# A change to a kernel

A Trainium2 kernel in raw Bass. Each change is traced through the code before it is run; then its result is given, and at the end why.

## The inputs

The reference program's inputs, by name, type and shape:

~~~text
x: float32 [12500, 64]
src: int32 [212500]
dst: int32 [212500]
edge_attr_16: float32 [212500, 16]
L0_gnn_enc_W: float32 [64, 64]
L0_gnn_enc_b: float32 [64]
L0_gnn_msg_W1: float32 [3, 144, 64]
L0_gnn_msg_b1: float32 [3, 64]
L0_gnn_msg_W2: float32 [3, 64, 64]
L0_gnn_msg_b2: float32 [3, 64]
L0_gnn_gru_Wih: float32 [3, 64, 192]
L0_gnn_gru_Whh: float32 [3, 64, 192]
L0_gnn_gru_bih: float32 [3, 192]
L0_gnn_gru_bhh: float32 [3, 192]
L0_gnn_ro_W1: float32 [64, 64]
L0_gnn_ro_b1: float32 [64]
L0_gnn_ro_W2: float32 [64, 64]
L0_gnn_ro_b2: float32 [64]
~~~

## The kernel

This version passes the check below. Parts that the changes do not touch are left out, as marked.

~~~python
import concourse.bass as bass
from concourse import mybir
from contextlib import ExitStack
F32 = mybir.dt.float32
BF16 = mybir.dt.bfloat16
I32 = mybir.dt.int32
U32 = mybir.dt.uint32
ALU = mybir.AluOpType
ACT = mybir.ActivationFunctionType
AX = mybir.AxisListType
LAYERS = 3
HID = 64
EDGE_DIM = 16
NODES = 12500
EDGES = 212500
EDGE_TILES = 8
STEP = EDGE_TILES * 128
STEPS = -(-EDGES // STEP)
WINDOW = 96
KEDGE = WINDOW + 1 + EDGE_DIM
GROUP = 4
GROUPS = STEPS // GROUP
BLOCKS = 2
RUN = EDGE_TILES // BLOCKS
PAIR = 2 * HID
HOT = WINDOW + 2
LOADS = 16 * (1 + GROUP)
LOOP_STEPS = 8
LOOPS = STEPS // LOOP_STEPS
CHUNK = 468
CPART = CHUNK // 4
CHUNKS = -(-NODES // CHUNK)
LOOPED = CHUNKS - 1
HALF = LOOP_STEPS // 2
NPAD = CHUNKS * CHUNK
NWIN = NPAD + WINDOW
MAX_PASSES = NODES // WINDOW + 1
LAST_NODES = NODES - (CHUNKS - 1) * CHUNK
LAST_PARTS = -(-LAST_NODES // 8) * 2
NLAST = (CHUNKS - 1) * CHUNK + LAST_PARTS * 4
GATHER_SLOTS = LOOP_STEPS
LAST_EDGES = EDGES - (STEPS - 1) * STEP
LAST_TILES = -(-LAST_EDGES // 128)
LAST_ROWS = LAST_EDGES - (LAST_TILES - 1) * 128
assert STEPS == GROUP * GROUPS and LAST_TILES == RUN + 1
SHORT = 16 * (EDGE_TILES - LAST_TILES)
CREDIT = GATHER_SLOTS
ROW_SLOTS = 4
PAIRS = CHUNKS // 2
X_PIECES = [(0, 1), (1, 4), (4, 9), (9, 14)]
ENC_PAIRS = PAIRS + 1
RANGES_AFTER = 10
WEIGHTS = 16
ONES = 6
assert CHUNKS == 2 * PAIRS + 1 and LOOPED == LOOPS
GRU_OPS = 6
NORM_OPS = 9
EPS = 1e-5
def build(nc, io):
    with ExitStack() as ctx:
        def sb(name, shape, dt=F32):
            return ctx.enter_context(nc.sbuf_tensor(name, shape, dt))
        def sem(name):
            return ctx.enter_context(nc.semaphore(name))
        p_tab = [nc.dram_tensor(f"p_tab{l}", [NPAD, HID], F32).ap() for l in range(LAYERS)]
        q_tab = [nc.dram_tensor(f"q_tab{l}", [NWIN, HID], F32).ap() for l in range(LAYERS)]
        rel_tab = nc.dram_tensor("rel_tab", [STEPS // 2, 2 * BLOCKS * 128], F32).ap()
        ident = sb("ident", [128, 128], BF16)
        zeros = sb("zeros", [128, CHUNK])
        iota_i = sb("iota_i", [128, HOT], I32)
        iota_f = sb("iota_f", [128, HOT])
# ... lines 72 to 91 left out
        bias_in = sb("bias_in", [HID, LAYERS])
# ... lines 93 to 100 left out
        masks = rel[:].rearrange("p s t -> p (s t)").bitcast(BF16).rearrange("p (b j g) -> p b j g", j=2, g=RUN)
# ... lines 102 to 116 left out
        state = sb("state", [128, NWIN])
# ... lines 118 to 124 left out
        hot_all = [sb(f"hot{s}", [128, GROUP * BLOCKS, HOT]) for s in range(2)]
# ... lines 126 to 135 left out
        both = pre_all[:].rearrange("p s g f -> p (s g f)")
# ... lines 137 to 146 left out
        zr = sb("zr", [128, CHUNK])
        n_hi = sb("n_hi", [128, CHUNK])
        zdiff = sb("zdiff", [128, CHUNK])
# ... lines 150 to 152 left out
        rn, npre, diff = n_hi[0:HID, :], zdiff[0:HID, :], h_next[0:HID, :]
# ... lines 154 to 157 left out
        x_rows = sb("x_rows", [CPART, 4, HID])
        y = sb("y", [CPART, 4, HID])
        yc = sb("yc", [CPART, 4, HID])
        ysq = sb("ysq", [CPART, 4, HID])
        ysum = sb("ysum", [CPART, 4])
        ymean = sb("ymean", [CPART, 4])
# ... lines 164 to 168 left out
        bank = [ctx.enter_context(nc.psum_tensor(f"bank{i}", [128, 512], F32)) for i in range(5)]
        iota_ps = bank[0][:, 0:WINDOW]
        sum_ps = bank[1]
        zr_ps, n_ps, pq_ps = bank[2], bank[3], bank[4]
        hott_ps = ctx.enter_context(nc.psum_tensor("hott_ps", [128, STEP], BF16))
        pre_ps = [ctx.enter_context(nc.psum_tensor(f"pre_ps{s}", [128, EDGE_TILES, HID], F32)) for s in range(2)]
        edge_ps = [pre_ps[s].rearrange("p g f -> p (g f)") for s in range(2)]
        low_ps, high_ps = (edge_ps[s][:, 0:STEPS] for s in range(2))
        apart_ps = hott_ps[:].bitcast(F32)[:, 0:1]
        node_ps = [bank[0][:, 0:BLOCKS * PAIR], hott_ps[:].bitcast(F32)[:, 0:BLOCKS * PAIR]]
        fold_ps = sum_ps[:, 0:WINDOW]
        count_ps = sum_ps[0:33, 128:128 + WINDOW + 1]
        consts = sem("consts")
        dst_in = sem("dst_in")
        steps_in = sem("steps_in")
        weights_in = sem("weights_in")
        extremes = sem("extremes")
        reduced = sem("reduced")
        ranges_ps = sem("ranges_ps")
        setup = sem("setup")
        vw_ps = sem("vw_ps")
# ... lines 190 to 207 left out
        hot_t_made = sem("hot_t_made")
        mixed = sem("mixed")
        with_edge = sem("with_edge")
        joined = sem("joined")
        masked = sem("masked")
        folded = sem("folded")
        spread_out = sem("spread_out")
        kept = sem("kept")
        counted = sem("counted")
        enc_in = sem("enc_in")
        x_in = [sem(f"x_in{q}") for q in range(len(X_PIECES))]
        w1_ps = sem("w1_ps")
        w1_sb = sem("w1_sb")
        enc_projected = sem("enc_projected")
        enc_staged = sem("enc_staged")
        stored = [sem(f"stored{s}") for s in range(2)]
        idx_in = [sem(f"idx_in{h}") for h in range(2)]
        edge_in = [sem(f"edge_in{s}") for s in range(2)]
        pace = sem("pace")
# ... lines 227 to 245 left out
        gru = sem("gru")
        n_ready = sem("n_ready")
# ... lines 248 to 254 left out
        norm = sem("norm")
        sd_ready = sem("sd_ready")
        out_done = sem("out_done")
        def done(k):
            return k + (CREDIT + 1)
        def slot_free(k, slots=2):
            return k + (CREDIT + 1 - slots)
        def single_free(k):
            return k + CREDIT
        def arrivals(k, s, each, slots=2):
            return (k - s) * (each // slots) + each
        def cols(c):
            return bass.ds(c * CHUNK, CHUNK)
        def before(l, c):
            return c + l * CHUNKS
        def stored_before(l, c):
            return 32 * (c + CHUNKS * l + ENC_PAIRS // 2)
        def all_stored(eng, l):
            eng.wait_ge(stored[0], 32 * (CHUNKS * l + ENC_PAIRS // 2))
            if l == 0:
                eng.wait_ge(stored[1], 32 * (ENC_PAIRS // 2))
        def enc_rows(table, i):
            rows = table.rearrange("(c p j) f -> p c (j f)", p=CPART, j=4)
            return rows[:, i::ENC_PAIRS]
        def settle(eng):
            eng.sem_inc(pace, 1)
        def load_flags(eng):
            eng.wait_ge(windows, 1)
            return (eng.value_load(flags[0:1, 0:1], min_val=1, max_val=MAX_PASSES),
                    eng.value_load(flags[0:1, 1:2], min_val=0, max_val=STEPS + MAX_PASSES))
        def run_slow(eng, l, passes, lead=None, front=None, back=None, trail=None, chunk_begin=None,
# ... lines 286 to 288 left out
            def part(what, i, k, g, j):
                if what:
                    n = i * LOOP_STEPS + j
                    what(l, n, k + n, (g[0] + n, g[1]), j % GATHER_SLOTS)
            def round_of_steps(i, k, g, first=False, final=False):
                for j in range(LOOP_STEPS):
                    if j + 2 < LOOP_STEPS or not final:
                        part(lead, i, k, g, j + 2)
                    if j + 1 < LOOP_STEPS or not final:
                        part(front, i, k, g, j + 1)
                    if j or not first:
                        part(trail, i, k, g, j - 1)
                    part(back, i, k, g, j)
# ... lines 302 to 323 left out
        def chunk_stages(m):
            i, j = m // LOOP_STEPS, m % LOOP_STEPS
            if i == 0:
                return []
            if i < LOOPS - 1:
                return [(i - 1, j)]
            return [(i - 1 + j // HALF, 2 * (j % HALF)), (i - 1 + j // HALF, 2 * (j % HALF) + 1)]
        def last_of(l, c):
            return l * STEPS + (8 * c + 7 if c < LOOPS - 1 else STEPS - HALF - 1 if c == LOOPS - 1 else STEPS - 1)
        def group_bases(eng, kind, g):
            return nc.values_load_multi_w_load_instructions(
                base_i[0:1, GROUP * g:GROUP * (g + 1)], engines=(kind,), min_val=0, max_val=NODES,
                skip_runtime_bounds_check_because="base_i is a destination, at most NODES")[1]
        def parts(c):
            return LAST_PARTS if isinstance(c, int) and c == CHUNKS - 1 else CPART
        def chunk_rows(table, c, n=CPART):
            rows = table.rearrange("(c p j) f -> c p j f", p=CPART, j=4)
            return rows[bass.ds(c, 1), 0:n].rearrange("o p j f -> (o p) j f")
        enc_ps_of = [(sum_ps, zr_ps), (n_ps, pq_ps)]
        def pq_view(ps, n=CPART):
            return ps[0:n, :].rearrange("p (j t f) -> p j t f", j=4, t=2)
# ... lines 345 to 370 left out
            def lead(l, m, k, g, s):
                if s % HALF == 0:
                    h = s // HALF
                    sp.wait_ge(added, done(k) - (HALF + 1))
                    settle(sp)
                    sp.dma_start(idx[h][:], io["src"][:, bass.ds(m, HALF), :]).then_inc(idx_in[h], 16)
            def front(l, m, k, g, s):
                s = s % 2
                if isinstance(m, int) and m == 0:
                    all_stored(sp, l)
                sp.wait_ge(combined, slot_free(k))
                settle(sp)
                sp.dma_start(pick[s][WINDOW + 1:KEDGE, :].rearrange("f (t p) -> f t p", p=128),
                             io["edge_k"][bass.ds(m, 1)].rearrange("o (t f) p -> f (o t) p", f=EDGE_DIM)).then_inc(edge_in[s], 16)
                base = sp.value_load(base_i[0:1, bass.ds(m, 1)], min_val=0, max_val=NODES)
                sp.dma_start(source[0:WINDOW, l, s, :], q_tab[l][bass.ds(base, WINDOW), :]).then_inc(edge_in[s], 16)
            def end_pass(l, w, k):
                sp.sem_inc(pass_read, 1)
                sp.wait_ge(windows, (passes + 1) * l + w + 2)
                settle(sp)
            def end_passes(l):
                sp.wait_ge(windows, (passes + 1) * (l + 1) + 1)
                settle(sp)
            def chunk_begin(l, c):
                pass
            def chunk_stage(l, j, c, last):
                if l == LAYERS - 1 and j == 2:
                    sp.wait_ge(norm, c * NORM_OPS + 1)
                    settle(sp)
                    sp.dma_start(x_rows[0:parts(c)], chunk_rows(io["x_pad"], c, parts(c))).then_inc(xr_in, 16)
# ... lines 401 to 403 left out
            def group_inputs(n, g):
                if n >= 2:
                    sp.wait_ge(mixed, GROUP * (n - 1))
                sp.dma_start(attrs[n % 2], io["edge_k"][GROUP * g:GROUP * (g + 1)].rearrange("s q p -> q s p")).then_inc(edges_in[n % 2], 16)
                wide = GROUP * BLOCKS * 128
                row = rel_tab.rearrange("p e -> (p e)")[wide * g:wide * (g + 1)]
                sp.dma_start(hot_rows[n % 2][0:WINDOW, :], row.unsqueeze(0).to_broadcast([WINDOW, wide])).then_inc(rows_in[n % 2], 16)
            def group_windows(l, n, g):
                bases = group_bases(sp, mybir.EngineType.SP, g)
                for j in range(GROUP):
                    here = q_tab[l][bass.ds(bases[j], WINDOW), :]
                    pairs = bass.AP(here.tensor, here.offset, [[HID, WINDOW], [1, PAIR]])
                    sp.dma_start(windows_sb[0:WINDOW, GROUP * (n % 2) + j, :], pairs).then_inc(edges_in[n % 2], 16)
            def fast_rows(c):
                if c:
                    sp.wait_ge(norm, (c - 1) * NORM_OPS + 1)
                sp.dma_start(x_rows[0:parts(c)], chunk_rows(io["x_pad"], c, parts(c))).then_inc(xr_in, 16)
# ... lines 421 to 476 left out
            def lead(l, m, k, g, s):
                h = s // HALF
                if s % HALF == 0:
                    pool.wait_ge(idx_in[h], arrivals(k, s, 16, LOOP_STEPS))
                pool.wait_ge(added, slot_free(k, GATHER_SLOTS))
                settle(pool)
                short = isinstance(m, int) and m == STEPS - 1
                for t in range(LAST_TILES if short else EDGE_TILES):
                    rows = LAST_ROWS if short and t == LAST_TILES - 1 else 128
                    pool.indirect_dma_start(
                        out=p_src[s][0:rows, t, :], out_offset=None, in_=p_tab[l][0:NODES, :],
                        in_offset=bass.IndirectOffsetOnAxis(ap=idx[h][0:rows, s % HALF, t:t + 1], axis=0)).then_inc(gathered[s], 16)
            def end_pass(l, w, k):
                pool.wait_ge(added, done(k))
                settle(pool)
                each = 16 * EDGE_TILES * STEPS // GATHER_SLOTS
                pool.inc_swdge_sem(gathered, [each] * (GATHER_SLOTS - 1) + [each - SHORT], mode="sub")
                pool.sem_inc(pass_read, 1)
# ... lines 495 to 552 left out
            def lead(l, m, k, g, s):
                s = s % 2
                pe.wait_ge(hot_t_ready, done(k))
                pe.wait_ge(pick_ready, single_free(k))
                for g in range(EDGE_TILES):
                    last = nc.tensor.transpose(hott_ps[0:WINDOW, g * 128:(g + 1) * 128], hot_t[s][:, g, :], ident[:])
                last.then_inc(flipped, 1)
            def front(l, m, k, g, s):
                s = s % 2
                pe.wait_ge(pick_ready, done(k))
                pe.wait_ge(edge_in[s], arrivals(k, s, 32))
                pe.wait_ge(added, slot_free(k))
                for g in range(EDGE_TILES):
                    last = nc.tensor.matmul(pre_ps[s][:, g, :], pick[s][0:KEDGE, g * 128:(g + 1) * 128],
                                            source[0:KEDGE, l, s, :], start=True, stop=True)
                last.then_inc(combined, 1)
            def back(l, m, k, g, s):
                s = s % 2
                pe.wait_ge(hot_ready, done(k))
                pe.wait_ge(msg_ready, done(k))
                pe.wait_ge(summed, single_free(k))
                for g in range(EDGE_TILES):
                    last = nc.tensor.matmul(sum_ps[0:HID + 1, 0:WINDOW], msg[s][:, g, :], hot[s][:, g, :],
                                            start=(g == 0), stop=(g == EDGE_TILES - 1))
                last.then_inc(scattered, 1)
            def chunk_begin(l, c):
                n, w = before(l, c), 4 * parts(c)
                pe.wait_ge(chunk_h_in, n + 1)
                if l == LAYERS - 1:
                    pe.wait_ge(hid_ready, c + 1)
                if l == 0:
                    settle(pe)
                    nc.tensor.matmul(n_ps[HID:128, 0:w], enc_w[HID:128, :], chunk[HID:128, 0:w],
                                     start=True, stop=True).then_inc(enc_ps, 1)
                    pe.wait_ge(enc_h, c + 1)
                for ps, g in ((zr_ps, 0), (n_ps, 2 * HID)):
                    nc.tensor.matmul(ps[:, 0:w], gate_w[HID:128, l, g:g + 128], chunk[HID:128, 0:w], start=True, stop=False)
# ... lines 590 to 630 left out
            def spread_step(k):
                l, n, s = k // STEPS, k // GROUP, k % GROUP
                pe.wait_ge(folded, k + 1)
                if l == 0:
                    parts_of = [(b, j) for b in range(BLOCKS) for j in range(2)]
                    for b, j in parts_of:
                        nc.tensor.matmul(count_ps, counts[n % 2][:, (s * BLOCKS + b) * 2 + j, :], hot_ones[n % 2][:, s * BLOCKS + b, 1 - j:HOT - j],
                                         start=(b + j == 0), stop=(b + j == 2))
                for b in range(BLOCKS):
                    last = nc.tensor.matmul(fold_ps, folds[:, b, :], hot_all[n % 2][:, s * BLOCKS + b, 1:WINDOW + 1],
                                            start=(b == 0), stop=(b == BLOCKS - 1))
                last.then_inc(spread_out, 1)
            def fast_chunk(l, c, j):
                n, w, here = before(l, c), 4 * parts(c), slice(c * CHUNK, c * CHUNK + 4 * parts(c))
                if j == 0:
                    if l == 0:
                        nc.tensor.matmul(n_ps[HID:128, 0:w], enc_w[HID:128, :], state[HID:128, here], start=True, stop=True).then_inc(enc_ps, 1)
                        pe.wait_ge(enc_h, c + 1)
                    pe.wait_ge(chunk_in, n + 1)
                    for ps, g in ((zr_ps, 0), (n_ps, 2 * HID)):
                        nc.tensor.matmul(ps[:, 0:w], gate_w[:, l, g:g + 128], state[:, here], start=True, stop=False)
                        end = nc.tensor.matmul(ps[:, 0:w], sum_w[:, l, g:g + 128], chunk_sum[:, 0:w], start=False, stop=True)
                    end.then_inc(gates_ps, 1)
                if j == 3:
                    pe.wait_ge(gru, GRU_OPS * (n + 1))
                    if l < LAYERS - 1:
                        hn = state[:, here].rearrange("q (p j) -> q j p", j=4)
                        for q in range(4):
                            end = nc.tensor.matmul(pq_ps[0:parts(c), q * PAIR:(q + 1) * PAIR], hn[HID:128, q, :],
                                                   w1_nodes[HID:128, l + 1, :], start=True, stop=True)
                        end.then_inc(projected, 1)
                    else:
                        nc.tensor.matmul(zr_ps[0:HID, 0:w], ro_w1[HID:128, :], state[HID:128, here],
                                         start=True, stop=True).then_inc(hid_ps, 1)
                if j == 4 and l == LAYERS - 1:
                    pe.wait_ge(hid_ready, c + 1)
                    hv = hid[:, 0:w].rearrange("q (p j) -> q j p", j=4)
                    for q in range(4):
                        end = nc.tensor.matmul(pq_ps[0:parts(c), q * HID:(q + 1) * HID], hv[:, q, :], ro_w2b[:],
                                               start=True, stop=True)
                    end.then_inc(y_ps, 1)
# ... lines 672 to 698 left out
        def _(act):
# ... lines 700 to 705 left out
            for i in range(ENC_PAIRS):
# ... lines 707 to 712 left out
                last.then_inc(enc_staged, 1)
            act.dma_start(state[HID:128, 0:NPAD], io["x_t"]).then_inc(state_in, 16)
            act.wait_ge(setup, 1)
            for l in range(LAYERS):
                act.wait_ge(vw_ps, l + 1)
                nc.scalar.copy(sum_w[:, l, 0:3 * HID], zr_ps[:, 0:3 * HID])
                nc.scalar.copy(gate_w[WINDOW - HID:HID, l, 0:3 * HID], n_ps[WINDOW - HID:HID, 0:3 * HID])
                nc.scalar.copy(count_w[HID:HID + 1, l, :], n_ps[HID:HID + 1, 0:3 * HID]).then_inc(vw_sb, 1)
            passes, slow = load_flags(act)
            act.wait_ge(cleared, ONES)
            act.wait_ge(bias_ready, 1)
            act.wait_ge(state_in, 16)
            def lead(l, m, k, g, s):
                s = s % 2
                act.wait_ge(flipped, done(k))
                act.wait_ge(combined, slot_free(k))
                nc.scalar.copy(pick[s][0:WINDOW, :], hott_ps[0:WINDOW, :]).then_inc(pick_ready, 1)
            def back(l, m, k, g, s):
                s = s % 2
                act.wait_ge(added, done(k))
                act.wait_ge(scattered, slot_free(k))
                nc.scalar.activation(msg[s][:, :, 0:HID], pre[s][:], ACT.Relu).then_inc(msg_ready, 1)
            def chunk_begin(l, c):
                n, w = before(l, c), 4 * parts(c)
                act.wait_ge(gru, n * GRU_OPS + 1)
                if l:
                    act.wait_ge(h_kept, CHUNKS * l + 1)
                settle(act)
                nc.scalar.copy(chunk[HID:128, 0:w], state[HID:128, bass.ds(c * CHUNK, w)]).then_inc(chunk_h_in, 1)
            def chunk_stage(l, j, c, last):
                n, w = before(l, c), 4 * parts(c)
                if j == 0:
                    act.wait_ge(summed, done(last))
                    settle(act)
                    nc.scalar.copy(chunk_sum[0:HID + 1, 0:w], sums[0:HID + 1, bass.ds(c * CHUNK, w)]).then_inc(chunk_in, 1)
                if j == 1:
                    act.wait_ge(gates_ps, n + 1)
                    nc.scalar.activation(zr[:, 0:w], zr_ps[:, 0:w], ACT.Sigmoid, bias=bias_zr[:, l:l + 1]).then_inc(zr_ready, 1)
                if j == 2:
                    act.wait_ge(gru, GRU_OPS * n + 4)
                    nc.scalar.activation(n_hi[HID:128, 0:w], npre[:, 0:w], ACT.Tanh, bias=bias_in[:, l:l + 1]).then_inc(n_ready, 1)
                if j == 3 and l < LAYERS - 1:
                    act.wait_ge(gru, GRU_OPS * (n + 1) + 1)
                    settle(act)
                    nc.scalar.copy(state[HID:128, bass.ds(c * CHUNK, w)], h_next[HID:128, 0:w]).then_inc(h_kept, 1)
                if j == 4 and l < LAYERS - 1:
                    act.wait_ge(projected, n + 2)
                    act.wait_ge(stored[0], stored_before(l, c))
                    nc.scalar.copy(stage[0:parts(c)].rearrange("p t j f -> p j t f"), pq_view(pq_ps, parts(c))).then_inc(staged, 1)
                    act.wait_ge(staged, n + 2)
                    act.dma_start(chunk_rows(p_tab[l + 1], c, parts(c)), stage[0:parts(c), 0]).then_inc(stored[0], 16)
                    act.dma_start(chunk_rows(q_tab[l + 1][0:NPAD, :], c, parts(c)), stage[0:parts(c), 1]).then_inc(stored[0], 16)
                if j == 4 and l == LAYERS - 1:
                    act.wait_ge(hid_ps, c + 2)
                    act.wait_ge(norm, c * NORM_OPS + 1)
                    nc.scalar.activation(hid[0:HID, 0:w], zr_ps[0:HID, 0:w], ACT.Relu, bias=ro_b1[:]).then_inc(hid_ready, 1)
                if j == 6 and l == LAYERS - 1:
                    act.wait_ge(norm, c * NORM_OPS + 8)
# ... lines 771 to 780 left out
            def fast_chunk(l, c, j):
                n, w, at = before(l, c), 4 * parts(c), c * CHUNK
                if j == 0:
                    act.wait_ge(kept, last_of(l, c) + 1)
                    nc.scalar.copy(chunk_sum[0:HID, 0:w], sums[0:HID, at + 1:at + 1 + w])
                    nc.scalar.copy(chunk_sum[HID:128, 0:w], sums[HID:128, at:at + w]).then_inc(chunk_in, 1)
                if j == 1:
                    act.wait_ge(gates_ps, n + 1)
                    nc.scalar.activation(zr[:, 0:w], zr_ps[:, 0:w], ACT.Sigmoid, bias=bias_zr[:, l:l + 1]).then_inc(zr_ready, 1)
                if j == 2:
                    act.wait_ge(gru, GRU_OPS * n + 3)
                    nc.scalar.activation(n_hi[HID:128, 0:w], npre[:, 0:w], ACT.Tanh, bias=bias_in[:, l:l + 1]).then_inc(n_ready, 1)
                if j == 4 and l < LAYERS - 1:
                    act.wait_ge(projected, n + 1)
                    act.wait_ge(stored[0], stored_before(l, c))
                    nc.scalar.copy(stage[0:parts(c)].rearrange("p t j f -> p j t f"), pq_view(pq_ps, parts(c))).then_inc(staged, 1)
                    act.wait_ge(staged, n + 1)
                    act.dma_start(chunk_rows(p_tab[l + 1], c, parts(c)), stage[0:parts(c), 0]).then_inc(stored[0], 16)
                    act.dma_start(chunk_rows(q_tab[l + 1][0:NPAD, :], c, parts(c)), stage[0:parts(c), 1]).then_inc(stored[0], 16)
                if j == 4 and l == LAYERS - 1:
                    act.wait_ge(hid_ps, c + 1)
                    nc.scalar.activation(hid[0:HID, 0:w], zr_ps[0:HID, 0:w], ACT.Relu, bias=ro_b1[:]).then_inc(hid_ready, 1)
                if j == 6 and l == LAYERS - 1:
                    act.wait_ge(norm, c * NORM_OPS + 7)
                    nc.scalar.activation(sd[0:parts(c)], veps[0:parts(c)], ACT.Sqrt).then_inc(sd_ready, 1)
                if j == 7 and l == LAYERS - 1:
                    act.wait_ge(norm, (c + 1) * NORM_OPS)
                    if c == CHUNKS - 1:
                        whole = LAST_NODES // 64 * 16
                        rows = io["out"][c * CHUNK:NODES, :].rearrange("(p j) f -> p j f", j=4)
                        act.dma_start(rows[0:whole], y_out[0:whole]).then_inc(out_done, 16)
                        act.dma_start(rows[whole:], y_out[whole:LAST_NODES // 4]).then_inc(out_done, 16)
                    else:
                        act.dma_start(chunk_rows(io["out"][0:(CHUNKS - 1) * CHUNK, :], c), y_out[:]).then_inc(out_done, 16)
            with act.If(slow == 0):
                act.wait_ge(enc_bias, 2)
                for l in range(LAYERS):
                    if l:
                        act.wait_ge(mixed, l * STEPS)
                    row = source[WINDOW:WINDOW + 1, l].rearrange("o t f -> o (t f)").unsqueeze(1)
                    nc.scalar.copy(windows_sb[WINDOW:WINDOW + 1], row.to_broadcast([1, 2 * GROUP, PAIR])).then_inc(bias_rows, 1)
                    for m in range(STEPS):
                        for c, j in chunk_stages(m):
                            fast_chunk(l, c, j)
                    for j in range(LOOP_STEPS):
                        fast_chunk(l, LOOPED, j)
                act.wait_ge(out_done, 16 * (CHUNKS + 1))
            with act.Else():
                for credit in (pick_ready, msg_ready):
                    act.sem_inc(credit, CREDIT)
                for credit in (staged, h_kept, hid_ready):
                    act.sem_inc(credit, 1)
                act.sem_inc(out_done, 16)
                act.wait_ge(vw_sb, LAYERS)
                nc.scalar.copy(sum_w[HID:HID + 1, :, 0:3 * HID], count_w[HID:HID + 1]).then_inc(vw_sb, 1)
                for l in range(LAYERS):
                    run_slow(act, l, passes, lead, None, back, None, chunk_begin, chunk_stage)
                act.wait_ge(out_done, 16 * (CHUNKS + 2))
        @block.vector
        def _(dve):
# ... lines 841 to 846 left out
            nc.vector.memset(units, 1.0)
            nc.vector.memset(sums[:, ENC_PAIRS * CHUNK:], 0.0).then_inc(sums_clear, 1)
            dve.wait_ge(consts, 2)
            dve.wait_ge(steps_in, 16)
            nc.vector.tensor_reduce(low_high[:, 0, :], dst_steps, AX.X, ALU.min)
            nc.vector.tensor_reduce(low_high[:, 1, :], dst_steps, AX.X, ALU.max).then_inc(extremes, 1)
            dve.wait_ge(extremes, 1)
            steps_on = ident[0:STEPS // 2, 0:STEPS // 2].unsqueeze(2).to_broadcast([STEPS // 2, STEPS // 2, 2])
# ... lines 855 to 860 left out
            nc.vector.tensor_tensor(masks[:, :, 1, :], runs, runs[:, :, 0:1].to_broadcast([128, STEPS * BLOCKS, RUN]),
                                    ALU.subtract).then_inc(prepared, 1)
            dve.wait_ge(first_in, 16)
            nc.vector.tensor_tensor(first_rel.rearrange("p (j e) -> p j e", j=2), first_i.rearrange("p (j e) -> p j e", j=2),
                                    low_high[:, 0, :].unsqueeze(2).to_broadcast([STEPS // 2, 2, BLOCKS * 128]), ALU.subtract).then_inc(first_done, 1)
            dve.wait_ge(prepared, 1)
            whole = masks[:, 0:STEPS * BLOCKS - 1, 1, :]
            nc.vector.tensor_reduce(far[:], whole, AX.XY, ALU.max)
            nc.vector.tensor_reduce(near[:], whole, AX.XY, ALU.min).then_inc(prepared, 1)
            dve.wait_ge(prepared, 2)
            nc.vector.tensor_scalar(apart[:], far[:], 1.0, None, ALU.is_gt)
# ... lines 872 to 875 left out
            def link(op):
                chain[0] += 1
                op.then_inc(setup, 1)
                dve.wait_ge(setup, chain[0])
# ... lines 880 to 913 left out
            def rel_of(m):
                return rel[:, bass.ds(m, 1), :].rearrange("p o g -> p (o g)").unsqueeze(2).to_broadcast([128, EDGE_TILES, WINDOW])
            node = iota_ps.unsqueeze(1).to_broadcast([128, EDGE_TILES, WINDOW])
            def lead(l, m, k, g, s):
                s = s % 2
                dve.wait_ge(flipped, slot_free(k))
                nc.vector.tensor_tensor(hot_t[s][:], rel_of(m), node, ALU.is_equal).then_inc(hot_t_ready, 1)
            def front(l, m, k, g, s):
                s = s % 2
                dve.wait_ge(scattered, slot_free(k))
                nc.vector.tensor_tensor(hot[s][:], rel_of(m), node, ALU.is_equal).then_inc(hot_ready, 1)
            def back(l, m, k, g, s):
                r, s = s, s % 2
                g, shorts = g
                if isinstance(m, int) and m == STEPS - 1:
                    shorts += 1
                landed = arrivals(g, r, 16 * EDGE_TILES, GATHER_SLOTS)
                dve.wait_ge(gathered[r], landed - SHORT * shorts if r == GATHER_SLOTS - 1 else landed)
                dve.wait_ge(combined, done(k))
                dve.wait_ge(msg_ready, slot_free(k))
                nc.vector.tensor_tensor(pre[s][:], pre_ps[s][:], p_src[r][:], ALU.add).then_inc(added, 1)
            def trail(l, m, k, g, s):
                base = dve.value_load(base_i[0:1, bass.ds(m, 1)], min_val=0, max_val=NODES)
                dve.wait_ge(scattered, done(k))
                dve.wait_ge(summed, single_free(k))
                here = bass.ds(base, WINDOW)
                nc.vector.tensor_tensor(sums[0:HID + 1, here], sum_ps[0:HID + 1, 0:WINDOW], sums[0:HID + 1, here],
                                        ALU.add).then_inc(summed, 1)
            def end_pass(l, w, k):
                dve.wait_ge(hot_ready, done(k))
                dve.wait_ge(pass_read, (passes * l + w + 1) * 2)
                nc.vector.tensor_scalar(rel[:], rel[:], float(-WINDOW), None, ALU.add)
                nc.vector.tensor_scalar(start_f[:], start_f[:], float(WINDOW), None, ALU.add).then_inc(window_step, 1)
                dve.wait_ge(window_step, (passes + 1) * l + w + 1)
                nc.vector.tensor_scalar(base_i[:], start_f[:], float(NODES), None, ALU.min).then_inc(windows, 1)
                dve.wait_ge(windows, (passes + 1) * l + w + 2)
                settle(dve)
            def end_passes(l):
                nc.vector.tensor_tensor(rel[:], dst_i[:], base_all[:].unsqueeze(2).to_broadcast([128, STEPS, EDGE_TILES]), ALU.subtract)
                nc.vector.tensor_copy(start_f[:], base_f).then_inc(window_step, 1)
                nc.vector.tensor_scalar(base_i[:], base_f, float(NODES), None, ALU.min).then_inc(windows, 1)
                dve.wait_ge(windows, (passes + 1) * (l + 1) + 1)
                settle(dve)
            def chunk_begin(l, c):
                w = 4 * parts(c)
                if l == 0:
                    dve.wait_ge(enc_ps, c + 1)
                    nc.vector.tensor_scalar(chunk[HID:128, 0:w], n_ps[HID:128, 0:w], enc_b[HID:128, :], None,
                                            ALU.add).then_inc(enc_h, 1)
            def chunk_stage(l, j, c, last):
                n, w = before(l, c), 4 * parts(c)
                g0 = GRU_OPS * n + 1
                if j == 1:
                    dve.wait_ge(chunk_in, n + 1)
                    dve.wait_ge(summed, done(last))
                    nc.vector.tensor_copy(sums[0:HID + 1, bass.ds(c * CHUNK, w)], zeros[0:HID + 1, 0:w]).then_inc(gru, 1)
                    dve.wait_ge(zr_ready, n + 1)
                    nc.vector.scalar_tensor_tensor(rn[:, 0:w], n_ps[HID:128, 0:w], bias_hn[HID:128, l:l + 1], zr[HID:128, 0:w],
                                                   ALU.add, ALU.mult).then_inc(gru, 1)
                    dve.wait_ge(gru, g0 + 2)
                    nc.vector.tensor_tensor(npre[:, 0:w], n_ps[0:HID, 0:w], rn[:, 0:w], ALU.add).then_inc(gru, 1)
                if j == 2:
                    dve.wait_ge(n_ready, n + 1)
                    nc.vector.tensor_tensor(diff[:, 0:w], chunk[HID:128, 0:w], n_hi[HID:128, 0:w], ALU.subtract).then_inc(gru, 1)
                    dve.wait_ge(gru, g0 + 4)
                    nc.vector.tensor_tensor(zdiff[HID:128, 0:w], zr[0:HID, 0:w], diff[:, 0:w], ALU.mult).then_inc(gru, 1)
                    dve.wait_ge(gru, g0 + 5)
                    if l < LAYERS - 1:
                        dve.wait_ge(projected, n + 1)
                        dve.wait_ge(h_kept, n + 1)
                    else:
                        dve.wait_ge(hid_ps, c + 1)
                    nc.vector.tensor_tensor(h_next[HID:128, 0:w], n_hi[HID:128, 0:w], zdiff[HID:128, 0:w], ALU.add).then_inc(gru, 1)
                if j == 5 and l == LAYERS - 1:
                    n0, p = c * NORM_OPS + 1, parts(c)
                    dve.wait_ge(y_ps, c + 1)
                    dve.wait_ge(xr_in, c * 16 + 16)
                    nc.vector.tensor_tensor(y[0:p], pq_ps[0:p, 0:4 * HID].rearrange("p (j f) -> p j f", j=4), x_rows[0:p], ALU.add).then_inc(norm, 1)
                    dve.wait_ge(norm, n0 + 1)
                    nc.vector.tensor_reduce(ysum[0:p], y[0:p], AX.X, ALU.add).then_inc(norm, 1)
                    dve.wait_ge(norm, n0 + 2)
                    nc.vector.tensor_scalar(ymean[0:p], ysum[0:p], 1.0 / HID, None, ALU.mult).then_inc(norm, 1)
                    dve.wait_ge(norm, n0 + 3)
                    nc.vector.tensor_tensor(yc[0:p], y[0:p], ymean[0:p].unsqueeze(2).to_broadcast([p, 4, HID]), ALU.subtract).then_inc(norm, 1)
                    dve.wait_ge(norm, n0 + 4)
                    nc.vector.tensor_tensor(ysq[0:p], yc[0:p], yc[0:p], ALU.mult).then_inc(norm, 1)
                    dve.wait_ge(norm, n0 + 5)
                    nc.vector.tensor_reduce(vsum[0:p], ysq[0:p], AX.X, ALU.add).then_inc(norm, 1)
                    dve.wait_ge(norm, n0 + 6)
                    nc.vector.tensor_scalar(veps[0:p], vsum[0:p], 1.0 / HID, EPS, ALU.mult, ALU.add).then_inc(norm, 1)
                if j == 6 and l == LAYERS - 1:
                    n0, p = c * NORM_OPS + 1, parts(c)
                    dve.wait_ge(sd_ready, c + 1)
                    nc.vector.reciprocal(rstd[0:p], sd[0:p]).then_inc(norm, 1)
                    dve.wait_ge(norm, n0 + 8)
                    dve.wait_ge(out_done, c * 16 + 16)
                    nc.vector.tensor_tensor(y_out[0:p], yc[0:p], rstd[0:p].unsqueeze(2).to_broadcast([p, 4, HID]), ALU.mult).then_inc(norm, 1)
            def make_hot(n):
                g = n % GROUPS
                first = rel_first[:, GROUP * g:GROUP * (g + 1), :].rearrange("p s b -> p (s b)").unsqueeze(2).to_broadcast([128, GROUP * BLOCKS, HOT])
                nc.vector.tensor_tensor(hot_all[n % 2][:], first, iota_f[:].unsqueeze(1).to_broadcast([128, GROUP * BLOCKS, HOT]), ALU.is_equal)
                if n < GROUPS:
                    runs = masks[:, GROUP * BLOCKS * g:GROUP * BLOCKS * (g + 1)].rearrange("p b j g -> p (b j) g")
                    nc.vector.tensor_reduce(run_counts[:], runs, AX.X, ALU.add).then_inc(counted, 1)
                    dve.wait_ge(counted, n + 1)
                    nc.vector.tensor_copy(counts[n % 2][:, :, 32], run_counts[:])
            def make_hot_t(n):
                rows = hot_rows[n % 2][0:WINDOW, :]
                dve.wait_ge(rows_in[n % 2], 16 * (n // 2 + 1))
                nc.vector.tensor_scalar(rows, rows, row_f[0:WINDOW, 0:1], None, ALU.is_equal).then_inc(hot_t_made, 1)
            def landed(k):
                m, l = k % STEPS, k // STEPS
                full = l * (STEPS // ROW_SLOTS) + m // ROW_SLOTS + 1
                short = l + (m == STEPS - 1) if m % ROW_SLOTS == (STEPS - 1) % ROW_SLOTS else 0
                return 16 * (EDGE_TILES * full - (EDGE_TILES - LAST_TILES) * short)
            def edge_sums(k):
                m, r = k % STEPS, k % ROW_SLOTS
                rows = p_src[r].rearrange("p t f -> p (t f)")
                dve.wait_ge(gathered[r], landed(k))
                dve.wait_ge(mixed, k + 1)
                nc.vector.tensor_tensor(rows, edge_ps[k % 2], rows, ALU.add).then_inc(with_edge, 1)
                five = [128, BLOCKS, 2, RUN, HID]
                dve.wait_ge(with_edge, k + 1)
                nc.vector.tensor_tensor(
                    both.rearrange("p (f b j g) -> p b j g f", b=BLOCKS, j=2, g=RUN),
                    rows.rearrange("p (b g f) -> p b g f", b=BLOCKS, g=RUN).unsqueeze(2).to_broadcast(five),
                    node_ps[k % 2].rearrange("p (b j f) -> p b j f", b=BLOCKS, j=2).unsqueeze(3).to_broadcast(five), ALU.add).then_inc(joined, 1)
                dve.wait_ge(joined, k + 1)
                runs = both.rearrange("p (f e) -> p f e", f=HID)
                edge_masks = masks[:, BLOCKS * m:BLOCKS * (m + 1)].rearrange("p b j g -> p (b j g)").unsqueeze(1).to_broadcast([128, HID, 2 * EDGE_TILES])
                nc.vector.scalar_tensor_tensor(runs, runs, 0.0, edge_masks, ALU.max, ALU.mult).then_inc(masked, 1)
            def fold(k):
                dve.wait_ge(masked, k + 1)
                nc.vector.tensor_reduce(folds[:].rearrange("p b (j f) -> p (b j) f", j=2), both.rearrange("p (f e g) -> p e f g", g=RUN, f=HID),
                                        AX.X, ALU.add).then_inc(folded, 1)
            def keep(k, base):
                dve.wait_ge(spread_out, k + 1)
                if k < STEPS:
                    here = bass.ds(base, WINDOW + 1)
                    nc.vector.tensor_tensor(state[32:33, here], count_ps[32:33, :], state[32:33, here], ALU.add)
                here = bass.ds(base + 1, WINDOW)
                nc.vector.tensor_tensor(sums[:, here], fold_ps, sums[:, here], ALU.add).then_inc(kept, 1)
            def fast_chunk(l, c, j):
                n, w, here = before(l, c), 4 * parts(c), slice(c * CHUNK, c * CHUNK + 4 * parts(c))
                g0 = GRU_OPS * n
                if j == 0 and l == 0:
                    dve.wait_ge(enc_ps, c + 1)
                    nc.vector.tensor_scalar(state[HID:128, here], n_ps[HID:128, 0:w], enc_b[HID:128, :], None,
                                            ALU.add).then_inc(enc_h, 1)
                if j == 1:
                    dve.wait_ge(chunk_in, n + 1)
                    nc.vector.memset(sums[:, c * CHUNK:c * CHUNK + (w if c < CHUNKS - 1 else w + 4)], 0.0).then_inc(gru, 1)
                    dve.wait_ge(zr_ready, n + 1)
                    nc.vector.scalar_tensor_tensor(rn[:, 0:w], n_ps[HID:128, 0:w], bias_hn[HID:128, l:l + 1], zr[HID:128, 0:w],
                                                   ALU.add, ALU.mult).then_inc(gru, 1)
                    dve.wait_ge(gru, g0 + 2)
                    nc.vector.tensor_tensor(npre[:, 0:w], n_ps[0:HID, 0:w], rn[:, 0:w], ALU.add).then_inc(gru, 1)
                if j == 2:
                    dve.wait_ge(n_ready, n + 1)
                    nc.vector.tensor_tensor(diff[:, 0:w], state[HID:128, here], n_hi[HID:128, 0:w], ALU.subtract).then_inc(gru, 1)
                    dve.wait_ge(gru, g0 + 4)
                    nc.vector.tensor_tensor(zdiff[HID:128, 0:w], zr[0:HID, 0:w], diff[:, 0:w], ALU.mult).then_inc(gru, 1)
                    dve.wait_ge(gru, g0 + 5)
                    nc.vector.tensor_tensor(state[HID:128, here], n_hi[HID:128, 0:w], zdiff[HID:128, 0:w], ALU.add).then_inc(gru, 1)
                if j == 5 and l == LAYERS - 1:
                    n0, p = c * NORM_OPS, parts(c)
                    dve.wait_ge(y_ps, c + 1)
                    dve.wait_ge(xr_in, c * 16 + 16)
                    nc.vector.tensor_tensor(y[0:p], pq_ps[0:p, 0:4 * HID].rearrange("p (j f) -> p j f", j=4), x_rows[0:p], ALU.add).then_inc(norm, 1)
                    dve.wait_ge(norm, n0 + 1)
                    nc.vector.tensor_reduce(ysum[0:p], y[0:p], AX.X, ALU.add).then_inc(norm, 1)
                    dve.wait_ge(norm, n0 + 2)
                    nc.vector.tensor_scalar(ymean[0:p], ysum[0:p], 1.0 / HID, None, ALU.mult).then_inc(norm, 1)
                    dve.wait_ge(norm, n0 + 3)
                    nc.vector.tensor_tensor(yc[0:p], y[0:p], ymean[0:p].unsqueeze(2).to_broadcast([p, 4, HID]), ALU.subtract).then_inc(norm, 1)
                    dve.wait_ge(norm, n0 + 4)
                    nc.vector.tensor_tensor(ysq[0:p], yc[0:p], yc[0:p], ALU.mult).then_inc(norm, 1)
                    dve.wait_ge(norm, n0 + 5)
                    nc.vector.tensor_reduce(vsum[0:p], ysq[0:p], AX.X, ALU.add).then_inc(norm, 1)
                    dve.wait_ge(norm, n0 + 6)
                    nc.vector.tensor_scalar(veps[0:p], vsum[0:p], 1.0 / HID, EPS, ALU.mult, ALU.add).then_inc(norm, 1)
                if j == 6 and l == LAYERS - 1:
                    n0, p = c * NORM_OPS, parts(c)
                    dve.wait_ge(sd_ready, c + 1)
                    nc.vector.reciprocal(rstd[0:p], sd[0:p]).then_inc(norm, 1)
                    dve.wait_ge(norm, n0 + 8)
                    if c:
                        dve.wait_ge(out_done, c * 16)
                    nc.vector.tensor_tensor(y_out[0:p], yc[0:p], rstd[0:p].unsqueeze(2).to_broadcast([p, 4, HID]), ALU.mult).then_inc(norm, 1)
            with dve.If(slow == 0):
                last_masks = masks[:, STEPS * BLOCKS - 1]
                dve.wait_ge(prepared, 4)
                nc.vector.memset(last_masks[:, 0, 1:], 0.0)
                nc.vector.memset(last_masks[:, 1, :], 0.0)
                nc.vector.memset(counts_all[:], 0.0)
                nc.vector.tensor_tensor(rel_first[:], dst_i[:].rearrange("p s (b g) -> p s b g", g=RUN)[:, :, :, 0],
                                        base_all[:].unsqueeze(2).to_broadcast([128, STEPS, BLOCKS]), ALU.subtract).then_inc(prepared, 1)
                dve.wait_ge(prepared, 5)
                make_hot(0)
                make_hot_t(0)
                dve.wait_ge(cleared, ONES)
                for l in range(LAYERS):
                    bases = None
                    for m in range(STEPS):
                        k = l * STEPS + m
                        edge_sums(k)
                        if m:
                            keep(k - 1, bases[(m - 1) % GROUP])
                        fold(k)
                        if m % GROUP == 0:
                            bases = group_bases(dve, mybir.EngineType.DVE, m // GROUP)
                        if m % GROUP == 1 and k // GROUP + 1 < LAYERS * GROUPS:
                            make_hot(k // GROUP + 1)
                        if m % GROUP == 2 and k // GROUP + 1 < LAYERS * GROUPS:
                            make_hot_t(k // GROUP + 1)
                        for c, j in chunk_stages(m):
                            fast_chunk(l, c, j)
                    keep(l * STEPS + STEPS - 1, bases[GROUP - 1])
                    for j in range(LOOP_STEPS):
                        fast_chunk(l, LOOPED, j)
            with dve.Else():
                for credit in (hot_t_ready, hot_ready, added, summed):
                    dve.sem_inc(credit, CREDIT)
                dve.sem_inc(gru, 1)
                dve.sem_inc(norm, 1)
                dve.wait_ge(prepared, 4)
                nc.vector.tensor_tensor(rel[:], dst_i[:], base_all[:].unsqueeze(2).to_broadcast([128, STEPS, EDGE_TILES]), ALU.subtract).then_inc(prepared, 1)
                dve.wait_ge(prepared, 5)
                for l in range(LAYERS):
                    if l:
                        dve.wait_ge(gru, GRU_OPS * CHUNKS * l + 1)
                    run_slow(dve, l, passes, lead, front, back, trail, chunk_begin, chunk_stage, end_pass, end_passes)
def kernel(**inputs):
# ... lines 1147 to 1151 left out
    def pad(v, n, fill=0):
        out = np.full((n,) + v.shape[1:], fill, v.dtype)
        out[:len(v)] = v
        return out
# ... lines 1156 to 1161 left out
    def gates(v):
        return v.reshape(v.shape[:-1] + (3, HID))[..., [1, 0, 2], :].reshape(v.shape)
# ... lines 1164 to 1198 left out
    for name, v in arrays.items():
# ... lines 1200 to 1203 left out
        io[name] = nc.dram_tensor(f"in_{name}", v.shape, dt, kind="ExternalInput").ap()
    io["out"] = nc.dram_tensor("out", (NODES, HID), F32, kind="ExternalOutput").ap()
# ... lines 1206 to 1209 left out
~~~

## The check

Each version is built for the chip and then run in the instruction-level simulator with its race detector on. The run must end, and the outputs must be finite and agree with the reference within bounds. A version can fail by a data race, a semaphore race, a deadlock, NaN or inf, wrong values, a read of memory that it has not written, or a refusal by the build. The simulator fills memory that was never written with NaN and refuses most reads of bytes that still belong to an earlier tile.

## Change 1, to the kernel above

~~~diff
--- before.py
+++ after.py
@@ -177,6 +177,8 @@
         apart_ps = hott_ps[:].bitcast(F32)[:, 0:1]
         node_ps = [bank[0][:, 0:BLOCKS * PAIR], hott_ps[:].bitcast(F32)[:, 0:BLOCKS * PAIR]]
         fold_ps = sum_ps[:, 0:WINDOW]
+        spots_ps = sum_ps[:, 256:256 + HOT]
+        masks_ps = [sum_ps[:, 384 + s * GROUP * 2 * EDGE_TILES:384 + (s + 1) * GROUP * 2 * EDGE_TILES] for s in range(2)]
         count_ps = sum_ps[0:33, 128:128 + WINDOW + 1]
         consts = sem("consts")
         dst_in = sem("dst_in")
@@ -214,6 +216,9 @@
         spread_out = sem("spread_out")
         kept = sem("kept")
         counted = sem("counted")
+        in_psum = sem("in_psum")
+        masks_made = sem("masks_made")
+        masks_in = sem("masks_in")
         enc_in = sem("enc_in")
         x_in = [sem(f"x_in{q}") for q in range(len(X_PIECES))]
         w1_ps = sem("w1_ps")
@@ -789,7 +794,7 @@
                     nc.scalar.activation(zr[:, 0:w], zr_ps[:, 0:w], ACT.Sigmoid, bias=bias_zr[:, l:l + 1]).then_inc(zr_ready, 1)
                 if j == 2:
                     act.wait_ge(gru, GRU_OPS * n + 3)
-                    nc.scalar.activation(n_hi[HID:128, 0:w], npre[:, 0:w], ACT.Tanh, bias=bias_in[:, l:l + 1]).then_inc(n_ready, 1)
+                    nc.scalar.activation(n_ps[HID:128, 0:w], npre[:, 0:w], ACT.Tanh, bias=bias_in[:, l:l + 1]).then_inc(n_ready, 1)
                 if j == 4 and l < LAYERS - 1:
                     act.wait_ge(projected, n + 1)
                     act.wait_ge(stored[0], stored_before(l, c))
@@ -812,14 +817,24 @@
                         act.dma_start(rows[whole:], y_out[whole:LAST_NODES // 4]).then_inc(out_done, 16)
                     else:
                         act.dma_start(chunk_rows(io["out"][0:(CHUNKS - 1) * CHUNK, :], c), y_out[:]).then_inc(out_done, 16)
+            def masks_of(n):
+                g = n % GROUPS
+                if n >= 2:
+                    act.wait_ge(masked, GROUP * (n - 1))
+                nc.scalar.copy(masks_ps[n % 2], masks[:, GROUP * BLOCKS * g:GROUP * BLOCKS * (g + 1)].rearrange("p b j g -> p (b j g)")).then_inc(masks_in, 1)
             with act.If(slow == 0):
                 act.wait_ge(enc_bias, 2)
+                act.wait_ge(masks_made, 1)
+                for n in range(2):
+                    masks_of(n)
                 for l in range(LAYERS):
                     if l:
                         act.wait_ge(mixed, l * STEPS)
                     row = source[WINDOW:WINDOW + 1, l].rearrange("o t f -> o (t f)").unsqueeze(1)
                     nc.scalar.copy(windows_sb[WINDOW:WINDOW + 1], row.to_broadcast([1, 2 * GROUP, PAIR])).then_inc(bias_rows, 1)
                     for m in range(STEPS):
+                        if m % GROUP == 0 and 2 <= l * GROUPS + m // GROUP + 1 < LAYERS * GROUPS:
+                            masks_of(l * GROUPS + m // GROUP + 1)
                         for c, j in chunk_stages(m):
                             fast_chunk(l, c, j)
                     for j in range(LOOP_STEPS):
@@ -1011,7 +1026,7 @@
             def make_hot(n):
                 g = n % GROUPS
                 first = rel_first[:, GROUP * g:GROUP * (g + 1), :].rearrange("p s b -> p (s b)").unsqueeze(2).to_broadcast([128, GROUP * BLOCKS, HOT])
-                nc.vector.tensor_tensor(hot_all[n % 2][:], first, iota_f[:].unsqueeze(1).to_broadcast([128, GROUP * BLOCKS, HOT]), ALU.is_equal)
+                nc.vector.tensor_tensor(hot_all[n % 2][:], first, spots_ps.unsqueeze(1).to_broadcast([128, GROUP * BLOCKS, HOT]), ALU.is_equal)
                 if n < GROUPS:
                     runs = masks[:, GROUP * BLOCKS * g:GROUP * BLOCKS * (g + 1)].rearrange("p b j g -> p (b j) g")
                     nc.vector.tensor_reduce(run_counts[:], runs, AX.X, ALU.add).then_inc(counted, 1)
@@ -1039,8 +1054,10 @@
                     rows.rearrange("p (b g f) -> p b g f", b=BLOCKS, g=RUN).unsqueeze(2).to_broadcast(five),
                     node_ps[k % 2].rearrange("p (b j f) -> p b j f", b=BLOCKS, j=2).unsqueeze(3).to_broadcast(five), ALU.add).then_inc(joined, 1)
                 dve.wait_ge(joined, k + 1)
+                if k % GROUP == 0:
+                    dve.wait_ge(masks_in, k // GROUP + 1)
                 runs = both.rearrange("p (f e) -> p f e", f=HID)
-                edge_masks = masks[:, BLOCKS * m:BLOCKS * (m + 1)].rearrange("p b j g -> p (b j g)").unsqueeze(1).to_broadcast([128, HID, 2 * EDGE_TILES])
+                edge_masks = masks_ps[k // GROUP % 2][:, k % GROUP * 2 * EDGE_TILES:(k % GROUP + 1) * 2 * EDGE_TILES].unsqueeze(1).to_broadcast([128, HID, 2 * EDGE_TILES])
                 nc.vector.scalar_tensor_tensor(runs, runs, 0.0, edge_masks, ALU.max, ALU.mult).then_inc(masked, 1)
             def fold(k):
                 dve.wait_ge(masked, k + 1)
@@ -1070,22 +1087,23 @@
                     nc.vector.tensor_tensor(npre[:, 0:w], n_ps[0:HID, 0:w], rn[:, 0:w], ALU.add).then_inc(gru, 1)
                 if j == 2:
                     dve.wait_ge(n_ready, n + 1)
-                    nc.vector.tensor_tensor(diff[:, 0:w], state[HID:128, here], n_hi[HID:128, 0:w], ALU.subtract).then_inc(gru, 1)
+                    nc.vector.tensor_tensor(n_ps[0:HID, 0:w], state[HID:128, here], n_ps[HID:128, 0:w], ALU.subtract).then_inc(gru, 1)
                     dve.wait_ge(gru, g0 + 4)
-                    nc.vector.tensor_tensor(zdiff[HID:128, 0:w], zr[0:HID, 0:w], diff[:, 0:w], ALU.mult).then_inc(gru, 1)
+                    nc.vector.tensor_tensor(zdiff[HID:128, 0:w], zr[0:HID, 0:w], n_ps[0:HID, 0:w], ALU.mult).then_inc(gru, 1)
                     dve.wait_ge(gru, g0 + 5)
-                    nc.vector.tensor_tensor(state[HID:128, here], n_hi[HID:128, 0:w], zdiff[HID:128, 0:w], ALU.add).then_inc(gru, 1)
+                    nc.vector.tensor_tensor(state[HID:128, here], n_ps[HID:128, 0:w], zdiff[HID:128, 0:w], ALU.add).then_inc(gru, 1)
                 if j == 5 and l == LAYERS - 1:
                     n0, p = c * NORM_OPS, parts(c)
                     dve.wait_ge(y_ps, c + 1)
                     dve.wait_ge(xr_in, c * 16 + 16)
-                    nc.vector.tensor_tensor(y[0:p], pq_ps[0:p, 0:4 * HID].rearrange("p (j f) -> p j f", j=4), x_rows[0:p], ALU.add).then_inc(norm, 1)
+                    ys = pq_ps[0:p, 0:4 * HID].rearrange("p (j f) -> p j f", j=4)
+                    nc.vector.tensor_tensor(ys, ys, x_rows[0:p], ALU.add).then_inc(norm, 1)
                     dve.wait_ge(norm, n0 + 1)
-                    nc.vector.tensor_reduce(ysum[0:p], y[0:p], AX.X, ALU.add).then_inc(norm, 1)
+                    nc.vector.tensor_reduce(ysum[0:p], ys, AX.X, ALU.add).then_inc(norm, 1)
                     dve.wait_ge(norm, n0 + 2)
                     nc.vector.tensor_scalar(ymean[0:p], ysum[0:p], 1.0 / HID, None, ALU.mult).then_inc(norm, 1)
                     dve.wait_ge(norm, n0 + 3)
-                    nc.vector.tensor_tensor(yc[0:p], y[0:p], ymean[0:p].unsqueeze(2).to_broadcast([p, 4, HID]), ALU.subtract).then_inc(norm, 1)
+                    nc.vector.tensor_tensor(yc[0:p], ys, ymean[0:p].unsqueeze(2).to_broadcast([p, 4, HID]), ALU.subtract).then_inc(norm, 1)
                     dve.wait_ge(norm, n0 + 4)
                     nc.vector.tensor_tensor(ysq[0:p], yc[0:p], yc[0:p], ALU.mult).then_inc(norm, 1)
                     dve.wait_ge(norm, n0 + 5)
@@ -1102,13 +1120,16 @@
                     nc.vector.tensor_tensor(y_out[0:p], yc[0:p], rstd[0:p].unsqueeze(2).to_broadcast([p, 4, HID]), ALU.mult).then_inc(norm, 1)
             with dve.If(slow == 0):
                 last_masks = masks[:, STEPS * BLOCKS - 1]
+                dve.wait_ge(enc_staged, ENC_PAIRS)
+                nc.vector.tensor_copy(spots_ps, iota_i[:]).then_inc(in_psum, 1)
                 dve.wait_ge(prepared, 4)
                 nc.vector.memset(last_masks[:, 0, 1:], 0.0)
-                nc.vector.memset(last_masks[:, 1, :], 0.0)
+                nc.vector.memset(last_masks[:, 1, :], 0.0).then_inc(masks_made, 1)
                 nc.vector.memset(counts_all[:], 0.0)
                 nc.vector.tensor_tensor(rel_first[:], dst_i[:].rearrange("p s (b g) -> p s b g", g=RUN)[:, :, :, 0],
                                         base_all[:].unsqueeze(2).to_broadcast([128, STEPS, BLOCKS]), ALU.subtract).then_inc(prepared, 1)
                 dve.wait_ge(prepared, 5)
+                dve.wait_ge(in_psum, 1)
                 make_hot(0)
                 make_hot_t(0)
                 dve.wait_ge(cleared, ONES)
~~~

### Trace

1. Hunks in order.
   - New views: `spots_ps` = `sum_ps` columns 256:354 (HOT = 98), and `masks_ps[0/1]` = columns 384:448 and 448:512. All lie in `bank[1]`.
   - New semaphores: `in_psum`, `masks_made`, `masks_in`.
   - ACT tanh output moves from `n_hi` to `n_ps[HID:128]`.
   - New ACT `masks_of(n)` copies 64 bf16 masks to `masks_ps[n % 2]`. It is called for n = 0, 1 up front, then once per group.
   - DVE `make_hot` reads `spots_ps` in place of `iota_f`.
   - DVE `edge_sums` waits on `masks_in` and reads `masks_ps`.
   - DVE GRU: the difference is kept in `n_ps[0:HID]` and tanh is read from `n_ps[HID:128]`.
   - DVE norm: `y` becomes the `pq_ps` view `ys`, updated in place.
   - DVE start: waits `enc_staged`, writes `spots_ps`, increments `masks_made`, waits `in_psum`.

2. Column overlap within `bank[1]`. `fold_ps` is 0:96, `count_ps` 128:225, spots 256:354 and masks 384:512. GROUP*2*EDGE_TILES = 64, so two slots end at exactly 512 fp32 = 2 KiB. No bytes overlap. A `start=True` matmul clears written bits across the bank but not data, and VectorE/ScalarE data is only read by engines here, so its contents survive.

3. First contents of spots. `nc.vector.tensor_copy(spots_ps, iota_i[:])` follows `enc_staged` at ENC_PAIRS, so the encoder's use of `sum_ps` through `enc_ps_of` is finished. DVE waits `in_psum` 1 before `make_hot(0)`. The int32 source converts to fp32 output, a 4-byte PSUM write, which is legal. The earlier fill of `iota_i` is followed by `dve.wait_ge(consts, 2)`; the fill itself is in left-out lines.

4. Mask slots, counted. STEPS = 208, GROUPS = 52. At m = 0, l = 0, n = 1 is skipped, having been loaded up front. At m = 4, n = 2 waits `masked` 4*(2-1) = 4, so steps 0..3 have stopped reading slot 0. At l = 0, m = 204, n = 52 waits 204 and uses slot 0, last read by group 50, steps 200..203. At l = 2, m = 204, n = 156 is refused by the bound. DVE at k = 4 waits `masks_in` 2, and at k = 208 waits 53. All of these are met by earlier ACT instructions, so the slot bytes are guarded both ways.

5. Does a cycle arise? ACT at step m waits `masked` >= k, which DVE reaches with step k-1. DVE at group G needs the copy ACT issues at the start of group G-1. Chunk waits at step m-1 ask ACT only for stages issued before that copy. At the start, ACT waits `masks_made`; DVE reaches it after `enc_staged`, whose ACT increments come earlier. No cycle appears in the printed lines.

6. Operand rules. `make_hot`: SBUF `first` with PSUM spots. `scalar_tensor_tensor`: SBUF `runs` with PSUM masks. Each GRU operation and the `ys` operations have one PSUM tensor input. The Trainium skill allows at most one PSUM tensor input on VectorE, and each new operation keeps to that. The new PSUM outputs are fp32.

7. GRU move. `gru` runs +1 for the memset, +2 for `rn`, +3 for `npre`. ACT tanh waits GRU_OPS*n+3, so DVE has finished reading `n_ps` before tanh overwrites its upper half. DVE waits `n_ready`, then g0+4, then g0+5. PE reuses `n_ps` for the next chunk only after its j == 3 wait on `gru` at GRU_OPS*(n+1), the increment of the last reader. This closes.

8. Norm move. `ys` is written after `y_ps`, and each later read follows its `norm` wait. PE's next write of `pq_ps` is the next chunk's j == 4 after `hid_ready` c+2. DVE's `yc` read is at j == 5 of chunk c. The next chunk's `hid_ready` follows PE's `hid_ps`, which follows `gru` increments that DVE makes later in its queue and that follow waited work. This closes.

9. Bank sharing between engines. The skill's PSUM page says TensorE, VectorE and ScalarE must not access one bank and quadrant at the same time, even at disjoint columns, and that guards must go by bank × quadrant. Previously, `sum_ps` on this path was written by PE in `spread_step` and read by DVE in `keep`. `keep(k-1)` waits `spread_out` k and precedes `fold(k)`, whose `folded` increment releases the next spread. The alternation is strict. Does it still hold for spots?

10. Follow l = 0, m = 1, k = 1. DVE issues `fold(1)`, which raises `folded` to 2. Next, with m % GROUP == 1, it issues `make_hot(1)`, which reads `spots_ps` on all 128 partitions for 8*98 = 784 elements. PE's `spread_step(1)` has `pe.wait_ge(folded, k + 1)`, i.e. 2, then writes `count_ps` (partitions 0..32) and `fold_ps` (all partitions), both in `bank[1]`. The same increment that releases PE immediately precedes DVE's read. DVE waits for nothing from PE before `make_hot(1)`, and PE waits for nothing after it. `spread_out` 2 is awaited only in `keep(1)`, during m = 2. PE write and DVE read of one bank are unordered, and overlap is the natural schedule.

11. The mask read. `edge_sums(k)` precedes `keep(k-1)`. After `folded` k, PE may run `spread_step(k-1)` while DVE reads `masks_ps` in `edge_sums(k)`. The wait on `mixed` k+1 might order it, depending on where PE issues its mix against its spread; `mix` is left out, so this stays possible only.

12. ACT against PE. `masks_of(2)` waits `masked` 4, which DVE gives in `edge_sums(3)`. `keep(2)` comes after it, so `spread_step(2)` may still be writing `bank[1]`. After `masked` 4, `fold(3)` also releases `spread_step(3)`. ACT has no wait on `spread_out` before its `masks_ps` write. This is a second unordered pair.

13. ACT against DVE. After `masks_made` 1, ACT copies masks 0 and 1 into `bank[1]`, while DVE goes on to `make_hot(0)` reading spots. Its waits are `prepared` 5 and `in_psum` 1, neither from ACT. `masks_in` is first awaited in `edge_sums(0)`. This third pair is met earliest in time, though intervening DVE work may separate it in practice.

14. Weighing. Bytes, values, counts and operands close. The bank discipline of `sum_ps` does not. Step 13 is the earliest unordered pair. Step 10 is the firmest, since one increment starts both accesses on every schedule. Wrong values are not expected from disjoint columns in a simulator, so the forecast is a reported PSUM bank conflict, a data race. The residual chance is that the detector compares bytes rather than banks.

Verdict before the run: it fails with a data race (chance of passing: 24 in 100).

### Result

The version failed with a data race.

~~~text
PsumBankConflict: PSUM bank conflict (core 0): DVE READ(bank1) and the earlier Activation WRITE(bank1) both use PSUM bank 1, partitions 0-31, and nothing orders them: the earlier instruction is Activation instruction #42 and engine DVE is only synchronized with Activation instructions through #40.
Prior Instruction I-34200 : ACT TensorCopy out=[dt.float32@bank1_set+448:[[512, 128], [1, 64]]] in=[dt.bfloat16@rel_set+64:[[3328, 128], [1, 64]]]  update:S[masks_in]++1
Current Instruction I-36811 : DVE TensorTensor wait:S[in_psum]>=1 out=[dt.float32@hot0_set:[[784, 128], [1, 784]]] in=[dt.float32@rel_first_set:[[416, 128], [1, 8], [0, 98]], dt.float32@bank1_set+256:[[512, 128], [0, 8], [1, 98]]] op=AluOpType.is_equal 
~~~

## Trying a fix

Step 13 found it. ACT #42 writes `bank1` column 448, which is `masks_ps[1]`, while DVE I-36811, in `make_hot(0)`, reads spots at column 256 and knows ACT only through #40. Steps 10 to 12 are the same slip: the spot reads, mask reads and mask writes all need turns.

~~~diff
--- before.py
+++ after.py
@@ -820,12 +820,12 @@
             def masks_of(n):
                 g = n % GROUPS
-                if n >= 2:
-                    act.wait_ge(masked, GROUP * (n - 1))
+                if n:
+                    act.wait_ge(kept, GROUP * n)
+                else:
+                    act.wait_ge(counted, 1)
                 nc.scalar.copy(masks_ps[n % 2], masks[:, GROUP * BLOCKS * g:GROUP * BLOCKS * (g + 1)].rearrange("p b j g -> p (b j g)")).then_inc(masks_in, 1)
             with act.If(slow == 0):
                 act.wait_ge(enc_bias, 2)
                 act.wait_ge(masks_made, 1)
-                for n in range(2):
-                    masks_of(n)
                 for l in range(LAYERS):
                     if l:
@@ -834,6 +834,6 @@
                     nc.scalar.copy(windows_sb[WINDOW:WINDOW + 1], row.to_broadcast([1, 2 * GROUP, PAIR])).then_inc(bias_rows, 1)
                     for m in range(STEPS):
-                        if m % GROUP == 0 and 2 <= l * GROUPS + m // GROUP + 1 < LAYERS * GROUPS:
-                            masks_of(l * GROUPS + m // GROUP + 1)
+                        if m % GROUP == 0:
+                            masks_of(l * GROUPS + m // GROUP)
                         for c, j in chunk_stages(m):
                             fast_chunk(l, c, j)
@@ -1042,5 +1042,5 @@
                 short = l + (m == STEPS - 1) if m % ROW_SLOTS == (STEPS - 1) % ROW_SLOTS else 0
                 return 16 * (EDGE_TILES * full - (EDGE_TILES - LAST_TILES) * short)
-            def edge_sums(k):
+            def edge_sums(k, base):
                 m, r = k % STEPS, k % ROW_SLOTS
                 rows = p_src[r].rearrange("p t f -> p (t f)")
@@ -1055,4 +1055,6 @@
                     node_ps[k % 2].rearrange("p (b j f) -> p b j f", b=BLOCKS, j=2).unsqueeze(3).to_broadcast(five), ALU.add).then_inc(joined, 1)
                 dve.wait_ge(joined, k + 1)
+                if m:
+                    keep(k - 1, base)
                 if k % GROUP == 0:
                     dve.wait_ge(masks_in, k // GROUP + 1)
@@ -1138,12 +1140,10 @@
                     for m in range(STEPS):
                         k = l * STEPS + m
-                        edge_sums(k)
-                        if m:
-                            keep(k - 1, bases[(m - 1) % GROUP])
+                        edge_sums(k, bases[(m - 1) % GROUP] if m else None)
+                        if m % GROUP == 1 and k // GROUP + 1 < LAYERS * GROUPS:
+                            make_hot(k // GROUP + 1)
                         fold(k)
                         if m % GROUP == 0:
                             bases = group_bases(dve, mybir.EngineType.DVE, m // GROUP)
-                        if m % GROUP == 1 and k // GROUP + 1 < LAYERS * GROUPS:
-                            make_hot(k // GROUP + 1)
                         if m % GROUP == 2 and k // GROUP + 1 < LAYERS * GROUPS:
                             make_hot_t(k // GROUP + 1)
~~~

`counted` 1 or `kept` 4n lets ACT write after earlier bank 1 uses; `masks_in` holds DVE until the copy ends. `keep(k - 1)` now precedes the mask read, and `make_hot` precedes `fold(k)`, so both stay between PE's spreads. The new handshake could deadlock if left-out PE order makes ACT need DVE's current step, though the printed stages need only earlier ones. A second fault in the moved `n_ps` or `pq_ps` data remains possible. Chance of passing: 80 in 100.

The patched version passed the check.

The run confirms the patch under the check; the patched version was not run on a chip. It cures the fault: ACT, DVE and PE take turns in `bank[1]`. It gives up the copy one group ahead, so DVE now waits for ACT's copy in the same step. "The printed stages need only earlier ones" is not exact: ACT's stage 0 awaits a `kept` of the same step, though behind `masks_of`. The wait on `masks_made` is now redundant.

## Why change 1 failed

The deciding rule is in the Trainium skill's PSUM page and in the message: two engines must be ordered by bank and 32-partition quadrant, not by address. In the passing kernel `iota_f` and `masks` were read from SBUF, so ACT copied no masks into this bank and `make_hot` read nothing from it.

A chip could be harmed: that page reports `PSUM_COLLISION` and wrong reads when such accesses overlap. Whether these two overlap in time was not run.

The trace in hindsight. Step 13 decided it, and step 14 puts that pair earliest, which the message bears out. One phrase in step 14 is false: "one increment starts both accesses". `folded` 2 releases only PE; `make_hot(1)` does not wait for it and simply follows `fold(1)` on DVE. The pair in step 10 is still unordered by the printed lines, but the failing run stopped before it.

The result settles step 14's doubt whether the detector compares bytes or banks: it compares banks. The patched version orders the other pairs too: step 10 by `make_hot` before `fold(k)`, step 11 by the mask read after `keep(k - 1)`, step 12 by ACT's wait on `kept`. Step 11 rested on the left-out `mix`; step 3 partly on left-out fills.

To carry over. When a constant or mask is moved into spare columns of a PSUM bank, list every engine that touches that bank and find a wait between each cross-engine pair in the same quadrant, start-up copies included. Check also that a semaphore which releases another engine's access to that bank and quadrant is not raised before the raising engine's own access there, unless another wait orders the two.
